# A change to a kernel

A Trainium2 kernel in raw Bass. Each change is traced through the code before it is run; then its result is given, and at the end why.

## The inputs

The reference program's inputs, by name, type and shape:

~~~text
x: float32 [8, 512, 1024]
cond_2048: float32 [8, 1024]
L0_cond_Wq: float32 [16, 512, 32]
L0_cond_Wk: float32 [16, 512, 32]
L0_cond_Wv: float32 [16, 512, 32]
L0_cond_Wo: float32 [512, 512]
L1_cond_coupling: float32 [1024, 1024]
L1_cond_bias: float32 [1024]
~~~

## The kernel

This version passes the check below.

~~~python
import concourse.bass as bass
from concourse import mybir
from contextlib import ExitStack
import struct
F32 = mybir.dt.float32
F16 = mybir.dt.float16
I32 = mybir.dt.int32
ALU = mybir.AluOpType
ACT = mybir.ActivationFunctionType
AX = mybir.AxisListType
P = 128
B = 8
T = 512
N = 1024
NC = N // P
KT = T // P
DK = 32
VROW = 2 * DK
COLS = NC * B
BANK = 512
NBANK = 8
HALVES = N // BANK
TILES = BANK // P
MASKED = -1e30
DT, EPS, ALPHA, BETA, CLAMP = 0.01, 0.08, 0.7, 0.8, 20.0
SHIFT = ALPHA / BETA
STAGES = 4
STEPS = T
RISE = DT / 2 * EPS
STEP = [DT / 2, DT / 2, DT, DT / 6]
THIRD = 5592405 / 2 ** 24
G1 = [1 - BETA * RISE, 1.0, 0.0]
G2 = [1 - BETA * RISE * G1[0], -BETA * RISE * G1[1], 1.0]
G3 = [1 - 2 * BETA * RISE * G2[0], -2 * BETA * RISE * G2[1], -2 * BETA * RISE * G2[2]]
P_SUM = [(k == 0) + 2 * G1[k] + 2 * G2[k] + G3[k] for k in range(3)]
Q_SUM = [-DT * RISE * G2[0], 1 - DT * RISE * G2[1], 2 - DT * RISE * G2[2]]
def single(x):
    return struct.unpack("f", struct.pack("f", x))[0]
CURVE = single(-STEP[3] / 3)
OFFSET = single((STEP[3] + THIRD) / CURVE)
Q_STEP = [single(THIRD * Q_SUM[1]), single(Q_SUM[2] / Q_SUM[1])]
Q_KEPT = 1 - THIRD - Q_STEP[0] - Q_STEP[0] * Q_STEP[1] - (CURVE * OFFSET - STEP[3] - THIRD)
P_ALL = 1 + P_SUM[1] + P_SUM[2]
Y_PART = single(1 + DT * RISE * G1[1])
CHUNKS = [(0, 3), (3, 8)]
NCH = len(CHUNKS)
ORDER = [(0, 0), (0, 1), (1, 0), (1, 1)]
PARTS = 2
FIRST, REST = range(PARTS)
SQ = 32
STRIPS = P // SQ
ROWS = PARTS * B
PE_STAGES = 2
UNROLLED = 2
TANH_EXP = 12
TANH_SCALE = 2.0 ** TANH_EXP
COUP_EXP = 14
UNIT_EXP = TANH_EXP + COUP_EXP
FORECASTS = [1.0, 1.5, 2.0]
DRIVE_LOADS = 8
MATRICES = 4
FILLED = MATRICES + 8
STORE_STEPS = 32
def build(nc, x, x_pt, cond, cond_p, wq, wk, wv, wo, coupling_t, bias_p, out_pt):
    ctx = ExitStack()
    with ctx:
        def sb(name, shape, dt=F32):
            return ctx.enter_context(nc.sbuf_tensor(name, shape, dt))
        def sem(name):
            return ctx.enter_context(nc.semaphore(name))
        drive = sb("drive", [P, T + 3, COLS])
        steps = drive[:, 1:1 + T, :]
        drive_cols = drive[:, :, :].rearrange("p t c -> p (t c)")
        coup = sb("coup", [P, NC, PARTS, STRIPS, NC, SQ], F16)
        tanh_parts = sb("tanh_parts", [P, 2, NC, ROWS], F16)
        xb = sb("xb", [P, KT, N])
        w_qkv = sb("w_qkv", [P, KT, 3 * DK])
        q_aug = sb("q_aug", [P, N])
        k_aug = sb("k_aug", [P, N])
        head_t = sb("head_t", [P, BANK])
        wo_sum = sb("wo_sum", [P, T])
        mask_v = sb("mask_v", [P, N])
        mask_bc = mask_v[0:DK + 1, :]
        v_t = mask_v[VROW:VROW + DK, :]
        v_sb = sb("v_sb", [P, NC, DK])
        stack_sum = v_sb[:, 0:STRIPS, :]
        probs = sb("probs", [P, 2, N])
        probs_t = sb("probs_t", [P, NC, BANK])
        neg_max = sb("neg_max", [P, NC])
        row_sum = sb("row_sum", [P, NC])
        inv_sum = sb("inv_sum", [P, NC])
        row_scale = sb("row_scale", [P, NC])
        ident = sb("ident", [P, P])
        stack = sb("stack", [P, P // DK, DK])
        ones_row = sb("ones_row", [1, P])
        col_max = sb("col_max", [P, NC])
        all_max = sb("all_max", [P, 1])
        top = sb("top", [1, 1])
        power = sb("power", [P, 1])
        inv_power = sb("inv_power", [P, 1])
        coup_scale = sb("coup_scale", [P, 1])
        cond_sb = sb("cond_sb", [P, NC, B])
        bias_sb = sb("bias_sb", [P, NC])
        xb_cols = xb[:, :, :].rearrange("p c n -> p (c n)")
        turned_sums = xb_cols[:, 0:NC * SQ].rearrange("p (c r) -> p c r", r=SQ)
        states = iter(range(NC * SQ, KT * N, COLS))
        def state():
            first = next(states)
            return xb_cols[:, first:first + COLS]
        units = state()
        unit = units[:, 0:len(FORECASTS)]
        inv_unit = units[:, 4:5]
        bounds = units[:, 8:12]
        q_st = [state() for s in range(STAGES)]
        q_raw = state()
        tanh_sb = state()
        square = state()
        square0 = state()
        cubic = state()
        base = state()
        z = state()
        z2 = state()
        z3 = state()
        z_first_part = state()
        forecast = state()
        drive_step = state()
        less_q = state()
        tanh_hat = state()
        p_st = state()
        p_raw = state()
        bias_b = state()
        drive_b = [state() for k in range(2)]
        drive_p = state()
        g0 = state()
        y = state()
        y_less = state()
        q_share = state()
        q_part = state()
        q_sum = [state() for k in range(3)]
        p_sum = [state() for k in range(4)]
        z_rest = state()
        ps = ctx.enter_context(nc.psum_tensor("ps", [P, NBANK, BANK], F32))
        score_ps = [ps[:, 0:2, :].rearrange("p a n -> p (a n)"), ps[:, 2:4, :].rearrange("p a n -> p (a n)")]
        turn_ps = [ps[:, 4, :], ps[:, 5, :]]
        head_ps = [ps[:, 6, :], ps[:, 2, :]]
        out_ps = [ps[:, 7, :], ps[:, 6, :]]
        wo_ps = ps[:, 6, :]
        qkv_ps = score_ps[0]
        small_ps = ps[:, 7, :]
        coup_loaded = [sem(f"coup_loaded{c}") for c in range(NC)]
        consts_loaded = sem("consts_loaded")
        wo_loaded = sem("wo_loaded")
        drive_loaded = sem("drive_loaded")
        x_loaded = sem("x_loaded")
        mask_loaded = sem("mask_loaded")
        stored = sem("stored")
        pool_ready = sem("pool_ready")
        stack_ready = sem("stack_ready")
        wo_summed = sem("wo_summed")
        wo_ready = sem("wo_ready")
        maxes_ready = sem("maxes_ready")
        max_turned = sem("max_turned")
        top_ready = sem("top_ready")
        max_spread = sem("max_spread")
        scale_ready = sem("scale_ready")
        unit_ready = sem("unit_ready")
        coup_high = sem("coup_high")
        coup_low = sem("coup_low")
        setup = sem("setup")
        qkv_done = sem("qkv_done")
        q_ready = sem("q_ready")
        k_ready = sem("k_ready")
        v_copied = sem("v_copied")
        mask_row_ready = sem("mask_row_ready")
        v_turned = sem("v_turned")
        v_ready = sem("v_ready")
        scores_done = sem("scores_done")
        max_ready = sem("max_ready")
        probs_ready = sem("probs_ready")
        turned = [sem("turned0"), sem("turned1")]
        turned_copied = [sem("turned_copied0"), sem("turned_copied1")]
        head_done = sem("head_done")
        head_ready = sem("head_ready")
        inv_ready = sem("inv_ready")
        row_scale_ready = sem("row_scale_ready")
        out_done = sem("out_done")
        out_added = sem("out_added")
        product_done = [sem(f"product_done{j}") for j in range(NCH)]
        product_turned = [sem(f"product_turned{j}") for j in range(NCH)]
        q_next = [sem(f"q_next{j}") for j in range(NCH)]
        tanh_ready = [sem(f"tanh_ready{j}") for j in range(NCH)]
        parts_ready = [sem(f"parts_ready{j}") for j in range(NCH)]
        start_ready = sem("start_ready")
        start_done = sem("start_done")
        start_hat = sem("start_hat")
        start_turned = sem("start_turned")
        forecast_ready = sem("forecast_ready")
        hat_ready = sem("hat_ready")
        square_ready = sem("square_ready")
        cubic_ready = sem("cubic_ready")
        q_share_ready = sem("q_share_ready")
        z_ready = sem("z_ready")
        q_part_ready = sem("q_part_ready")
        side_ready = sem("side_ready")
        traced = sem("traced")
        def cols(t, blocks):
            return t[:, B * blocks[0]:B * blocks[1]]
        def by_block(t, blocks):
            return cols(t, blocks).rearrange("p (c b) -> p c b", b=B)
        def product(stage, j):
            w = CHUNKS[j][1] - CHUNKS[j][0]
            return ps[:, NCH * (stage % 2) + j, 0:w * SQ]
        def turned_sum(j, part):
            return turned_sums[:, CHUNKS[j][0]:CHUNKS[j][1], B * part:B * (part + 1)]
        def first_sums():
            return turned_sums[:, :, B * FIRST:B * (FIRST + 1)]
        def all_blocks(t):
            return t.rearrange("p (c b) -> p c b", b=B)
        def tanh_part(parity, j, part):
            return tanh_parts[:, parity, CHUNKS[j][0]:CHUNKS[j][1], B * part:B * (part + 1)]
        def coup_stage(c):
            first = T - (NC - c) * N // COLS
            return steps[:, first:first + N // COLS, :].rearrange("p t c -> p (t c)")
        def coup_strip(c, g):
            return coup_stage(c).rearrange("p (c g i) -> p g c i", g=STRIPS, i=SQ)[:, g, :, :]
        def wait_if_any(engine, semaphore, count):
            if not (isinstance(count, int) and count == 0):
                engine.wait_ge(semaphore, count)
        block = ctx.enter_context(nc.Block())
        @block.sync
        def _(sp):
            for i, w in enumerate((wq, wk, wv)):
                sp.dma_start(w_qkv[:, :, DK * i:DK * (i + 1)],
                             w.rearrange("(c p) d -> p c d", p=P)).then_inc(consts_loaded, 16)
            sp.dma_start(cond_sb[:, :, :], cond_p).then_inc(consts_loaded, 16)
            sp.dma_start(bias_sb[:, :], bias_p).then_inc(consts_loaded, 16)
            def load(b):
                wait_if_any(sp, qkv_done, b)
                sp.dma_start(xb[:, :, :], x[bass.ds(b, 1), :, :].rearrange("o (c p) n -> p (o c) n", p=P))\
                  .then_inc(x_loaded, 16)
                wait_if_any(sp, k_ready, b)
                wait_if_any(sp, mask_row_ready, b)
                sp.dma_start(mask_bc[:, :], cond[bass.ds(b, 1), :].broadcast_to([DK + 1, N]))\
                  .then_inc(mask_loaded, 16)
            load(0)
            for c in range(NC):
                sp.dma_start(coup_stage(c), coupling_t[P * c:P * (c + 1), :]).then_inc(coup_loaded[c], 16)
            for i in range(DRIVE_LOADS):
                if i == DRIVE_LOADS - DRIVE_LOADS // 4:
                    sp.wait_ge(coup_high, NC)
                    sp.wait_ge(coup_low, NC)
                s = slice(i * T // DRIVE_LOADS, (i + 1) * T // DRIVE_LOADS)
                sp.dma_start(steps[:, s, :], x_pt[:, s, :]).then_inc(drive_loaded, 16)
            with sp.Fori(1, B) as b:
                load(b)
            with sp.Fori(0, T // STORE_STEPS) as i:
                sp.wait_ge(traced, i * STORE_STEPS + (1 + STORE_STEPS))
                sp.dma_start(out_pt[:, bass.ds(i * STORE_STEPS, STORE_STEPS), :],
                             steps[:, bass.ds(i * STORE_STEPS, STORE_STEPS), :]).then_inc(stored, 16)
            sp.wait_ge(stored, 16 * (T // STORE_STEPS))
        @block.gpsimd
        def _(pool):
            nc.gpsimd.memset(ident[:, :], 0.0).then_inc(pool_ready, 1)
            pool.wait_ge(pool_ready, 1)
            nc.gpsimd.memset(stack[:, :, :], 0.0).then_inc(pool_ready, 1)
            pool.wait_ge(pool_ready, 2)
            nc.gpsimd.affine_select(out=ident[:, :], in_=ident[:, :], compare_op=ALU.not_equal, fill=1.0,
                                    base=0, pattern=[[-1, P]], channel_multiplier=1).then_inc(pool_ready, 1)
            pool.wait_ge(pool_ready, 3)
            nc.gpsimd.affine_select(out=stack[:, :, :], in_=stack[:, :, :], compare_op=ALU.not_equal,
                                    fill=1.0, base=0, pattern=[[-DK, P // DK], [-1, DK]],
                                    channel_multiplier=1).then_inc(pool_ready, 1)
            fills = [(wo_sum[:, :], 0.0), (ones_row[:, :], 1.0), (head_t[:, :], 0.0),
                     (q_aug[:, :], 0.0), (k_aug[:, :], 0.0), (q_aug[DK:DK + 1, :], 1.0),
                     (drive[:, 0, :], 0.0), (drive[:, 1 + T:3 + T, :], 0.0)]
            for i, (buffer, value) in enumerate(fills):
                pool.wait_ge(pool_ready, 4 + i)
                nc.gpsimd.memset(buffer, value).then_inc(pool_ready, 1)
        @block.scalar
        def _(act):
            act.dma_start(probs[:, :, :].rearrange("p a (c n) -> p (a c) n", n=T),
                          wo.rearrange("(c p) n -> p c n", p=P)).then_inc(wo_loaded, 16)
            def copy_turned(b, t):
                act.wait_ge(turned[1], b * NC + (t + 1))
                q0 = P * (t % TILES)
                if t % TILES == 0:
                    wait_if_any(act, head_done, b * HALVES + t // TILES)
                nc.scalar.activation(probs_t[:, 4:8, q0:q0 + P],
                                     turn_ps[1].rearrange("p (k q) -> p k q", q=P), ACT.Copy)\
                  .then_inc(turned_copied[1], 1)
            def copy_q_v(b):
                act.wait_ge(qkv_done, b + 1)
                nc.scalar.activation(q_aug[0:DK, :], qkv_ps[0:DK, :], ACT.Copy).then_inc(q_ready, 1)
                nc.scalar.activation(v_t[:, :], qkv_ps[2 * DK:3 * DK, :], ACT.Copy).then_inc(v_copied, 1)
            def copy_head(b, half):
                act.wait_ge(head_done, b * HALVES + (half + 1))
                wait_if_any(act, out_done, b * NC + TILES * half)
                nc.scalar.activation(head_t[:, :], head_ps[half], ACT.Copy).then_inc(head_ready, 1)
            def attend(b, more):
                for t in range(NC):
                    act.wait_ge(max_ready, b * NC + (t + 1))
                    if t < 2:
                        wait_if_any(act, turned[1], b * NC)
                    else:
                        act.wait_ge(turned[1], b * NC + (t - 1))
                    nc.scalar.activation(probs[:, t % 2, :], score_ps[t % 2], ACT.Exp,
                                         bias=neg_max[:, t:t + 1],
                                         accum_out=row_sum[:, t:t + 1]).then_inc(probs_ready, 1)
                    if t == TILES + 1:
                        copy_head(b, 0)
                    if t >= 1:
                        copy_turned(b, t - 1)
                if more:
                    copy_q_v(b + 1)
                copy_turned(b, NC - 1)
                copy_head(b, 1)
            act.wait_ge(pool_ready, FILLED)
            copy_q_v(0)
            act.wait_ge(scale_ready, 1)
            for c in range(NC):
                for g in range(STRIPS):
                    last = nc.scalar.activation(coup[:, c, 0, g, :, :], coup_strip(c, g), ACT.Copy,
                                                scale=coup_scale[:, 0:1])
                last.then_inc(coup_high, 1)
            attend(0, True)
            with act.Fori(1, B - 1) as b:
                attend(b, True)
            attend(B - 1, False)
            def tanh(q, j, count):
                act.wait_ge(q_next[j], count)
                nc.scalar.activation(cols(tanh_sb, CHUNKS[j]), cols(q, CHUNKS[j]), ACT.Tanh, scale=unit_of[1.0])\
                  .then_inc(tanh_ready[j], 1)
            def first_part_as_now(parity, j, count):
                act.wait_ge(tanh_ready[j], count)
                nc.scalar.activation(tanh_part(parity, j, FIRST), by_block(tanh_sb, CHUNKS[j]), ACT.Copy,
                                     scale=TANH_SCALE).then_inc(parts_ready[j], 1)
            def forecast_tanh(factor, forecasts, made):
                act.wait_ge(parts_ready[NCH - 1], act.snap(made * PARTS))
                act.wait_ge(forecast_ready, forecasts)
                nc.scalar.activation(tanh_hat[:, :], forecast[:, :], ACT.Tanh, scale=unit_of[factor])\
                  .then_inc(hat_ready, 1)
            def first_part_from_forecast(parity, forecasts, made):
                act.wait_ge(hat_ready, forecasts)
                act.wait_ge(parts_ready[NCH - 1], act.snap(made * PARTS))
                for j in range(NCH):
                    nc.scalar.activation(tanh_part(parity, j, FIRST), by_block(tanh_hat, CHUNKS[j]), ACT.Copy,
                                         scale=TANH_SCALE).then_inc(parts_ready[j], 1)
            unit_of = {}
            act.wait_ge(unit_ready, 1)
            for i, factor in enumerate(FORECASTS):
                unit_of[factor] = act.alloc_register(f"unit{i}")
                act.load(unit_of[factor], unit[0:1, i:i + 1].bitcast(I32))
            for j in range(NCH):
                tanh(q_st[0], j, 1)
            for j in range(NCH):
                act.wait_ge(tanh_ready[j], 1)
                nc.scalar.activation(tanh_part(1, j, FIRST), by_block(tanh_sb, CHUNKS[j]), ACT.Copy,
                                     scale=TANH_SCALE).then_inc(start_ready, 1)
            for j in range(NCH):
                first_part_as_now(0, j, 1)
            nc.scalar.activation(square[:, :], q_st[0][:, :], ACT.Square, scale=unit_of[1.0]).then_inc(square_ready, 1)
            nc.scalar.activation(tanh_hat[:, :], q_st[0][:, :], ACT.Tanh, scale=unit_of[1.0]).then_inc(start_hat, 1)
            act.wait_ge(start_hat, 1)
            act.wait_ge(start_done, 1)
            act.wait_ge(parts_ready[NCH - 1], PARTS)
            for j in range(NCH):
                nc.scalar.activation(tanh_part(1, j, FIRST), by_block(tanh_hat, CHUNKS[j]), ACT.Copy,
                                     scale=TANH_SCALE).then_inc(parts_ready[j], 1)
            with act.Fori(1, 1 + STAGES * STEPS, STAGES * UNROLLED) as now:
                for u in range(STAGES * UNROLLED):
                    s = u % STAGES
                    following = (s + 1) % STAGES
                    parity = following % 2
                    made = act.snap(now + 1)
                    q = q_st[following] if following else q_raw
                    for j in range(NCH):
                        tanh(q, j, made)
                    if following == 0:
                        act.wait_ge(side_ready, now)
                    nc.scalar.activation(square[:, :], q_st[following][:, :], ACT.Square, scale=unit_of[1.0]).then_inc(square_ready, 1)
                    if following % 2 == 1:
                        forecast_tanh(2.0 if following == 1 else 1.5, act.snap(made >> 1), made)
                    first_part_from_forecast(1 - parity, act.snap(made >> 1), made)
                    if s == 0:
                        nc.scalar.activation(q_share[:, :], q_st[0][:, :], ACT.Copy, scale=Q_KEPT)\
                          .then_inc(q_share_ready, STAGES)
                        nc.scalar.activation(q_part[:, :], q_st[1][:, :], ACT.Copy, scale=1 - Y_PART)\
                          .then_inc(q_part_ready, STAGES)
                    now = made
        @block.tensor
        def _(pe):
            pe.wait_ge(stack_ready, 1)
            pe.wait_ge(wo_loaded, 16)
            wo_rows = probs[:, :, :].rearrange("p a (c n) -> p (a c) n", n=T)
            for c in range(KT):
                last = nc.tensor.matmul(wo_ps, stack_sum[:, :, :].rearrange("p g d -> p (g d)"), wo_rows[:, c, :],
                                        start=(c == 0), stop=(c == KT - 1))
            last.then_inc(wo_summed, 1)
            def scores(b, t):
                if t == 1:
                    wait_if_any(pe, probs_ready, b * NC)
                    wait_if_any(pe, head_ready, b * HALVES)
                if t >= 2:
                    pe.wait_ge(probs_ready, b * NC + (t - 1))
                for h in range(HALVES):
                    last = nc.tensor.matmul(score_ps[t % 2][:, BANK * h:BANK * (h + 1)],
                                            q_aug[:, P * t:P * (t + 1)], k_aug[:, BANK * h:BANK * (h + 1)],
                                            start=True, stop=True)
                last.then_inc(scores_done, 1)
            def turn(b, t):
                pe.wait_ge(probs_ready, b * NC + (t + 1))
                for h in range(2):
                    if t == 0 and h == 0:
                        pe.wait_ge(v_ready, b + 1)
                    elif t == 0:
                        wait_if_any(pe, turned_copied[h], b * NC)
                    else:
                        pe.wait_ge(turned_copied[h], b * NC + t)
                    for k in range(4):
                        kb = 4 * h + k
                        last = nc.tensor.transpose(turn_ps[h][:, P * k:P * (k + 1)],
                                                   probs[:, t % 2, P * kb:P * (kb + 1)], ident[:, :])
                    last.then_inc(turned[h], 1)
            def head(b, half):
                for h in range(2):
                    pe.wait_ge(turned_copied[h], b * NC + TILES * (half + 1))
                if half == 0:
                    wait_if_any(pe, out_added, b * NC)
                for k in range(NC):
                    g = k % STRIPS
                    last = nc.tensor.matmul(head_ps[half][DK * g:DK * (g + 1), :], v_sb[:, k, :], probs_t[:, k, :],
                                            start=(k < STRIPS), stop=(k >= NC - STRIPS),
                                            tile_position=(0, DK * g), skip_group_check=True)
                last.then_inc(head_done, 1)
            def output(done, t):
                pe.wait_ge(head_ready, done * HALVES + (t // TILES + 1))
                if t >= 2:
                    pe.wait_ge(out_added, done * NC + (t - 1))
                q0 = P * (t % TILES)
                nc.tensor.matmul(out_ps[t % 2], head_t[:, q0:q0 + P], wo_sum[:, :], start=True, stop=True)\
                  .then_inc(out_done, 1)
            def project(b):
                pe.wait_ge(x_loaded, b * 16 + 16)
                if not isinstance(b, int) or b > 0:
                    pe.wait_ge(probs_ready, b * NC - 1)
                for h in range(HALVES):
                    for c in range(KT):
                        last = nc.tensor.matmul(qkv_ps[0:3 * DK, BANK * h:BANK * (h + 1)], w_qkv[:, c, :],
                                                xb[:, c, BANK * h:BANK * (h + 1)],
                                                start=(c == 0), stop=(c == KT - 1))
                last.then_inc(qkv_done, 1)
            def attend(b, more):
                pe.wait_ge(v_copied, b + 1)
                wait_if_any(pe, turned_copied[0], b * NC)
                pe.wait_ge(q_ready, b + 1)
                pe.wait_ge(k_ready, b + 1)
                pe.wait_ge(mask_row_ready, b + 1)
                scores(b, 0)
                for c in range(NC):
                    last = nc.tensor.transpose(turn_ps[0][:, DK * c:DK * (c + 1)],
                                               v_t[:, P * c:P * (c + 1)],
                                               ident[VROW:VROW + DK, VROW:VROW + DK])
                last.then_inc(v_turned, 1)
                for t in range(1, NC):
                    scores(b, t)
                    if t == TILES + 1:
                        head(b, 0)
                    turn(b, t - 1)
                    if t <= TILES and not (isinstance(b, int) and b == 0):
                        output(b - 1, TILES + t - 1)
                    if t > TILES + 1:
                        output(b, t - TILES - 2)
                if more:
                    project(b + 1)
                turn(b, NC - 1)
                for t in range(2, TILES):
                    output(b, t)
                head(b, 1)
            pe.wait_ge(consts_loaded, 16 * 5)
            project(0)
            pe.wait_ge(maxes_ready, 2)
            pe.wait_ge(pool_ready, FILLED)
            nc.tensor.transpose(small_ps[0:1, 0:P], all_max[:, :], ident[:, :]).then_inc(max_turned, 1)
            pe.wait_ge(top_ready, 1)
            nc.tensor.matmul(small_ps[:, 0:1], ones_row[:, :], top[:, :], start=True, stop=True)\
              .then_inc(max_spread, 1)
            pe.wait_ge(wo_ready, 1)
            attend(0, True)
            with pe.Fori(1, B - 1) as b:
                attend(b, True)
            attend(B - 1, False)
            for t in range(TILES, NC):
                output(B - 1, t)
            def products(s, kj, j, begins, ends):
                n0, n1 = CHUNKS[j]
                for k in range(*CHUNKS[kj]):
                    for part in range(PARTS):
                        for g in range(STRIPS):
                            last = nc.tensor.matmul(
                                product(s, j)[SQ * g:SQ * g + ROWS, :],
                                tanh_parts[:, s % 2, k, :],
                                coup[:, k, part, g, n0:n1, :].rearrange("p c i -> p (c i)"),
                                start=begins and k == CHUNKS[kj][0] and part == 0,
                                stop=ends and k == CHUNKS[kj][1] - 1 and part == PARTS - 1,
                                tile_position=(0, SQ * g), skip_group_check=True)
                return last
            pe.wait_ge(start_ready, NCH + 1)
            for kj, j in ORDER:
                last = products(1, kj, j, kj == 0, kj == NCH - 1)
            last.then_inc(start_done, 1)
            with pe.Fori(PARTS, PARTS * (1 + STAGES * STEPS), PARTS * PE_STAGES) as parts:
                for s in range(PE_STAGES):
                    seen = [False] * NCH
                    left = [NCH] * NCH
                    for place, (kj, j) in enumerate(ORDER):
                        if not seen[kj]:
                            pe.wait_ge(parts_ready[kj], parts)
                            seen[kj] = True
                        left[j] -= 1
                        last = products(s, kj, j, left[j] == NCH - 1, left[j] == 0)
                        if left[j] == 0:
                            last.then_inc(product_done[j], 1)
                        if place == len(ORDER) // 2:
                            after = pe.snap(parts + PARTS)
                    parts = after
        @block.vector
        def _(dve):
            V = nc.vector
            def axpy(out, a, factor, c, op1=ALU.add):
                return V.scalar_tensor_tensor(out=out, in0=a, scalar=factor, in1=c, op0=ALU.mult, op1=op1)
            dve.wait_ge(pool_ready, MATRICES)
            for g in range(STRIPS):
                last = V.tensor_reduce(stack_sum[:, g, :], stack[:, :, :].rearrange("p i d -> p d i"), AX.X, ALU.add)
            last.then_inc(stack_ready, 1)
            dve.wait_ge(wo_summed, 1)
            dve.wait_ge(pool_ready, MATRICES + 1)
            V.tensor_copy(wo_sum[:, :], wo_ps).then_inc(wo_ready, 1)
            def row_max(b, t):
                dve.wait_ge(scores_done, b * NC + (t + 1))
                V.tensor_reduce(neg_max[:, t:t + 1], score_ps[t % 2], AX.X, ALU.max, negate=True)\
                 .then_inc(max_ready, 1)
            def copy_turned_low(b, t):
                dve.wait_ge(turned[0], b * NC + (t + 1))
                q0 = P * (t % TILES)
                if t % TILES == 0:
                    wait_if_any(dve, head_done, b * HALVES + t // TILES)
                V.tensor_copy(probs_t[:, 0:4, q0:q0 + P], turn_ps[0].rearrange("p (k q) -> p k q", q=P))\
                 .then_inc(turned_copied[0], 1)
            def scale_rows(b, half):
                r = slice(TILES * half, TILES * (half + 1))
                dve.wait_ge(probs_ready, b * NC + TILES * (half + 1))
                V.reciprocal(inv_sum[:, r], row_sum[:, r]).then_inc(inv_ready, 1)
                dve.wait_ge(inv_ready, b * HALVES + (half + 1))
                V.tensor_tensor(row_scale[:, r].rearrange("p (c o) -> p c o", o=1),
                                inv_sum[:, r].rearrange("p (c o) -> p c o", o=1),
                                cond_sb[:, r, bass.ds(b, 1)], ALU.mult).then_inc(row_scale_ready, 1)
            def add_output(done, t):
                dve.wait_ge(out_done, done * NC + (t + 1))
                dve.wait_ge(row_scale_ready, done * HALVES + (t // TILES + 1))
                column = steps[:, :, bass.ds(done + B * t, 1)].rearrange("p t o -> p (t o)")
                axpy(column, out_ps[t % 2], row_scale[:, t:t + 1], column).then_inc(out_added, 1)
            dve.wait_ge(consts_loaded, 16 * 5)
            dve.wait_ge(pool_ready, FILLED)
            def scale_k(b):
                dve.wait_ge(qkv_done, b + 1)
                dve.wait_ge(mask_loaded, b * 16 + 16)
                axpy(k_aug[0:DK, :], qkv_ps[DK:2 * DK, :], DK ** -0.5, mask_bc[0:DK, :], ALU.mult)\
                    .then_inc(k_ready, 1)
                V.tensor_scalar(k_aug[DK:DK + 1, :], mask_bc[DK:DK + 1, :], -MASKED, MASKED, ALU.mult, ALU.add)\
                 .then_inc(mask_row_ready, 1)
            def attend(b, more):
                dve.wait_ge(v_turned, b + 1)
                V.tensor_copy(v_sb[:, :, :].rearrange("p c d -> p (c d)"), turn_ps[0][:, 0:NC * DK])\
                 .then_inc(v_ready, 1)
                for t in range(NC):
                    row_max(b, t)
                    if t >= 1:
                        copy_turned_low(b, t - 1)
                    if 1 <= t <= TILES and not (isinstance(b, int) and b == 0):
                        add_output(b - 1, TILES + t - 1)
                    if t == TILES + 1:
                        scale_rows(b, 0)
                    if t > TILES + 1:
                        if isinstance(b, int) and b == 0:
                            dve.wait_ge(drive_loaded, 16 * DRIVE_LOADS)
                        add_output(b, t - TILES - 2)
                if more:
                    scale_k(b + 1)
                copy_turned_low(b, NC - 1)
                for t in range(2, TILES):
                    add_output(b, t)
                scale_rows(b, 1)
            for c in range(NC):
                dve.wait_ge(coup_loaded[c], 16)
                last = V.tensor_reduce(col_max[:, c:c + 1], coup_stage(c), AX.X, ALU.max,
                                       apply_absolute_value=True)
            last.then_inc(maxes_ready, 1)
            dve.wait_ge(maxes_ready, 1)
            V.tensor_reduce(all_max[:, :], col_max[:, :], AX.X, ALU.max).then_inc(maxes_ready, 1)
            scale_k(0)
            dve.wait_ge(max_turned, 1)
            V.tensor_reduce(top[:, :], small_ps[0:1, 0:P], AX.X, ALU.max).then_inc(top_ready, 1)
            dve.wait_ge(max_spread, 1)
            V.tensor_scalar(all_max[:, :], small_ps[:, 0:1], 2.0 ** -64, 2.0 ** 100, ALU.max, ALU.min)\
             .then_inc(setup, 1)
            dve.wait_ge(setup, 1)
            V.tensor_scalar(power[:, :].bitcast(I32), all_max[:, :].bitcast(I32), 0x7f800000, None,
                            ALU.bitwise_and).then_inc(setup, 1)
            dve.wait_ge(setup, 2)
            V.reciprocal(inv_power[:, :], power[:, :]).then_inc(setup, 1)
            dve.wait_ge(setup, 3)
            V.tensor_scalar(coup_scale[:, :], inv_power[:, :], 2.0 ** COUP_EXP, None, ALU.mult)\
             .then_inc(scale_ready, 1)
            dve.wait_ge(scale_ready, 1)
            for c in range(NC):
                dve.wait_ge(coup_high, c + 1)
                for g in range(STRIPS):
                    last = V.scalar_tensor_tensor(out=coup[:, c, 1, g, :, :], in0=coup_strip(c, g),
                                                  scalar=coup_scale[:, 0:1], in1=coup[:, c, 0, g, :, :],
                                                  op0=ALU.mult, op1=ALU.subtract)
                last.then_inc(coup_low, 1)
            attend(0, True)
            with dve.Fori(1, B - 1) as b:
                attend(b, True)
            attend(B - 1, False)
            for t in range(TILES, NC):
                add_output(B - 1, t)
            for i, factor in enumerate(FORECASTS):
                last = V.tensor_scalar(unit[:, i:i + 1], power[:, :], factor * 2.0 ** -UNIT_EXP, None, ALU.mult)
            last.then_inc(unit_ready, 1)
            last = V.tensor_scalar(inv_unit[:, :], inv_power[:, :], 2.0 ** UNIT_EXP, None, ALU.mult)
            for i, bound in enumerate([-CLAMP, CLAMP, -CLAMP - SHIFT, CLAMP - SHIFT]):
                last = V.tensor_scalar(bounds[:, i:i + 1], inv_power[:, :], 2.0 ** UNIT_EXP, single(bound),
                                       ALU.mult, ALU.mult)
            last.then_inc(setup, 1)
            V.memset(ps[:, 0:2 * NCH, :].rearrange("p a n -> p (a n)"), 0.0)
            V.memset(tanh_parts[:, 1, :, B * REST:B * (REST + 1)], 0.0).then_inc(start_ready, 1)
            dve.wait_ge(setup, 4)
            V.tensor_scalar(q_st[0][:, :], cond_sb[:, :, :].rearrange("p c b -> p (c b)"), inv_unit[:, 0:1], None,
                            ALU.mult)
            V.tensor_scalar(p_st[:, :], cond_sb[:, :, :].rearrange("p c b -> p (c b)"), -SHIFT, inv_unit[:, 0:1],
                            ALU.add, ALU.mult)
            V.memset(z[:, :], 0.0).then_inc(setup, 1)
            dve.wait_ge(setup, 5)
            for c in range(NC):
                last = V.tensor_scalar(cols(y, (c, c + 1)), cols(z, (c, c + 1)), bias_sb[:, c:c + 1],
                                       -SHIFT, ALU.add, ALU.add)
            last.then_inc(setup, 1)
            dve.wait_ge(setup, 6)
            for j in range(NCH):
                V.engine_nop().then_inc(q_next[j], 1)
            V.tensor_scalar(bias_b[:, :], y[:, :], inv_unit[:, 0:1], None, ALU.mult).then_inc(setup, 1)
            dve.wait_ge(setup, 7)
            axpy(drive_b[1][:, :], steps[:, 1, :], inv_unit[:, 0:1], bias_b[:, :])
            axpy(drive_b[0][:, :], steps[:, 0, :], inv_unit[:, 0:1], bias_b[:, :]).then_inc(setup, 1)
            dve.wait_ge(setup, 8)
            V.tensor_tensor(drive_p[:, :], drive_b[0][:, :], p_st[:, :], ALU.subtract).then_inc(setup, 1)
            def turn_product(s, j, now):
                dve.wait_ge(product_done[j], now)
                V.transpose(turned_sums[:, CHUNKS[j][0]:CHUNKS[j][1], :].rearrange("p c r -> p (c r)"),
                            product(s, j)).then_inc(product_turned[j], 1)
            def q_of(s, j, now):
                dve.wait_ge(product_turned[j], now)
                out = q_st[s + 1] if s + 1 < STAGES else q_raw
                axpy(by_block(out, CHUNKS[j]), turned_sum(j, REST), STEP[s],
                     by_block(base, CHUNKS[j])).then_inc(q_next[j], 1)
            def rest_of(parity, j, made):
                dve.wait_ge(tanh_ready[j], made)
                axpy(tanh_part(parity, j, REST), by_block(tanh_sb, CHUNKS[j]), TANH_SCALE,
                     tanh_part(1 - parity, j, FIRST), ALU.subtract).then_inc(parts_ready[j], 1)
            def cubic_of(stage, made):
                dve.wait_ge(square_ready, made)
                V.scalar_tensor_tensor(out=cubic[:, :], in0=square[:, :], scalar=-3.0 if stage < 3 else OFFSET,
                                       in1=q_st[stage][:, :], op0=ALU.add, op1=ALU.mult)\
                 .then_inc(cubic_ready, 1)
            def base_of(stage, made):
                dve.wait_ge(cubic_ready, made)
                axpy(base[:, :], cubic[:, :], -STEP[stage] / 3 if stage < 3 else CURVE, z_first_part[:, :])
            def with_first_part(stage, out, z_of_stage, made):
                dve.wait_ge(z_ready, made)
                return axpy(all_blocks(out), first_sums(), STEP[stage], all_blocks(z_of_stage))
            def z_of_first():
                return axpy(z[:, :], drive_p[:, :], DT / 2, q_st[0][:, :]).then_inc(z_ready, 1)
            def z_of_second():
                axpy(z2[:, :], g0[:, :], -DT / 2 * RISE, z[:, :]).then_inc(z_ready, 1)
            def y_of():
                axpy(y[:, :], drive_p[:, :], DT / Y_PART, q_st[0][:, :]).then_inc(side_ready, 1)
            def y_less_g0():
                axpy(y_less[:, :], g0[:, :], -DT * RISE * G1[0] / Y_PART, y[:, :])
            def z_of_third(now):
                dve.wait_ge(q_part_ready, now)
                axpy(z3[:, :], y_less[:, :], Y_PART, q_part[:, :]).then_inc(z_ready, 1)
            def q_sum_g0():
                axpy(q_sum[0][:, :], g0[:, :], Q_SUM[0] / (DT / 2), drive_p[:, :])
            def q_sum_r1():
                axpy(q_sum[1][:, :], q_sum[0][:, :], DT / 2 / Q_SUM[1], q_st[1][:, :]).then_inc(side_ready, 1)
            def q_sum_r2(now):
                dve.wait_ge(side_ready, now)
                axpy(q_sum[2][:, :], q_st[2][:, :], Q_STEP[1], q_sum[1][:, :])
            def z_without_last(now):
                dve.wait_ge(q_share_ready, now)
                axpy(z_rest[:, :], q_sum[2][:, :], Q_STEP[0], q_share[:, :]).then_inc(z_ready, 1)
            def forecast_third(made):
                dve.wait_ge(q_next[NCH - 1], made)
                axpy(forecast[:, :], q_st[0][:, :], -0.5, q_st[1][:, :]).then_inc(forecast_ready, 1)
            def drive_step_of(now_at):
                V.tensor_tensor(drive_step[:, :], drive_b[1 - now_at][:, :], drive_b[now_at][:, :], ALU.subtract)
            def less_q_of():
                axpy(less_q[:, :], drive_step[:, :], DT, q_st[0][:, :], ALU.subtract)
            def forecast_first(made):
                dve.wait_ge(q_next[NCH - 1], made)
                axpy(forecast[:, :], less_q[:, :], 1 / 3, q_st[3][:, :]).then_inc(forecast_ready, 1)
            def g0_of():
                axpy(g0[:, :], p_st[:, :], -BETA, q_st[0][:, :])
            def p_sum_g0():
                axpy(p_sum[0][:, :], g0[:, :], P_SUM[0] / P_ALL, q_st[0][:, :], ALU.subtract)
            def p_sum_r1():
                axpy(p_sum[1][:, :], q_st[1][:, :], P_SUM[1] / P_ALL, p_sum[0][:, :])
            def p_sum_q2():
                axpy(p_sum[2][:, :], q_st[2][:, :], P_SUM[2] / P_ALL, p_sum[1][:, :])
            def p_sum_q3(made):
                dve.wait_ge(q_next[NCH - 1], made)
                axpy(p_sum[3][:, :], q_st[3][:, :], 1 / P_ALL, p_sum[2][:, :]).then_inc(side_ready, 1)
            def p_next(now):
                dve.wait_ge(side_ready, now)
                axpy(p_raw[:, :], p_sum[3][:, :], DT / 6 * EPS * P_ALL, p_st[:, :])
            def clip_p():
                V.tensor_scalar(p_st[:, :], p_raw[:, :], bounds[:, 2:3], bounds[:, 3:4], ALU.max, ALU.min)
            def look_ahead(into, at):
                axpy(drive_b[into][:, :], drive_cols[:, bass.ds(at, COLS)], inv_unit[:, 0:1], bias_b[:, :])
            def drive_less_p(now_at):
                V.tensor_tensor(drive_p[:, :], drive_b[now_at][:, :], p_st[:, :], ALU.subtract)
            def clip_q(made):
                dve.wait_ge(q_next[NCH - 1], made)
                V.tensor_scalar(q_st[0][:, :], q_raw[:, :], bounds[:, 0:1], bounds[:, 1:2], ALU.max, ALU.min)\
                 .then_inc(side_ready, 1)
            def trace(at):
                at = drive_cols[:, bass.ds(at, COLS)]
                axpy(at, q_st[0][:, :], unit[:, 0:1], at).then_inc(traced, 1)
            dve.wait_ge(setup, 9)
            z_of_first()
            for j in range(NCH):
                dve.wait_ge(start_ready, NCH + 1)
                rest_of(0, j, 1)
            cubic_of(0, 1)
            dve.wait_ge(start_done, 1)
            for j in range(NCH):
                last = V.transpose(turned_sums[:, CHUNKS[j][0]:CHUNKS[j][1], :].rearrange("p c r -> p (c r)"),
                                   product(1, j))
            last.then_inc(start_turned, 1)
            dve.wait_ge(start_turned, 1)
            with_first_part(0, z_first_part, z, 1).then_inc(setup, 1)
            dve.wait_ge(setup, 10)
            base_of(0, 1)
            axpy(g0[:, :], p_st[:, :], -BETA, q_st[0][:, :]).then_inc(setup, 1)
            dve.wait_ge(setup, 11)
            drive_step_of(0)
            def until_rest(s, now_at, now):
                following = (s + 1) % STAGES
                parity = following % 2
                made = after(now)
                turn_product(s, 0, now)
                if s == 0:
                    y_of()
                if s == 1:
                    trace((now - 2) * (COLS // STAGES))
                if s == 2:
                    p_sum_q2()
                if s == 3:
                    look_ahead(now_at, (now + 2 * STAGES) * (COLS // STAGES))
                q_of(s, 0, now)
                if s == 0:
                    z_of_second()
                if s == 1:
                    z_of_third(now)
                if s == 2:
                    z_without_last(now)
                if s == 3:
                    clip_p()
                turn_product(s, 1, now)
                rest_of(parity, 0, made)
                q_of(s, 1, now)
                if s == 0:
                    y_less_g0()
                    q_sum_g0()
                if s == 1:
                    q_sum_r1()
                if s == 2:
                    p_sum_q3(made)
                if s == 3:
                    drive_less_p(1 - now_at)
                    clip_q(made)
                rest_of(parity, 1, made)
                if s == 0:
                    forecast_third(made)
                    with_first_part(1, z_first_part, z2, made)
                return made
            def after_rest(s, now_at, made):
                if s == 0:
                    cubic_of(1, made)
                    p_sum_g0()
                    base_of(1, made)
                if s == 1:
                    with_first_part(2, z_first_part, z3, made)
                    p_sum_r1()
                    cubic_of(2, made)
                    q_sum_r2(made - 1)
                    base_of(2, made)
                    less_q_of()
                if s == 2:
                    forecast_first(made)
                    with_first_part(3, z_first_part, z_rest, made)
                    cubic_of(3, made)
                    p_next(made - 1)
                    base_of(3, made)
                if s == 3:
                    dve.wait_ge(side_ready, made - 1)
                    z_of_first()
                    g0_of()
                    with_first_part(0, z_first_part, z, made)
                    cubic_of(0, made)
                    drive_step_of(1 - now_at)
                    base_of(0, made)
            def after(now):
                return now + 1 if isinstance(now, int) else dve.snap(now + 1)
            def stage(s, now_at, now):
                made = until_rest(s, now_at, now)
                after_rest(s, now_at, made)
                return made
            between = [((u + 1) % STAGES, (u + 1) // STAGES % 2) for u in range(STAGES * UNROLLED - 1)]
            made = until_rest(0, 0, 1)
            with dve.Fori(2, 2 + STAGES * (STEPS - UNROLLED), STAGES * UNROLLED) as now:
                after_rest(0, 0, now)
                for s, now_at in between:
                    now = stage(s, now_at, now)
                until_rest(0, 0, now)
            now = 2 + STAGES * (STEPS - UNROLLED)
            after_rest(0, 0, now)
            for s, now_at in between:
                now = stage(s, now_at, now)
            trace(STEPS * COLS)
def kernel(x, cond_2048, L0_cond_Wq, L0_cond_Wk, L0_cond_Wv, L0_cond_Wo, L1_cond_coupling, L1_cond_bias):
    import numpy as np
    import concourse.bacc as bacc
    from concourse.bass_utils import run_bass_kernel_spmd
    x, cond, coupling, bias = (np.asarray(a) for a in (x, cond_2048, L1_cond_coupling, L1_cond_bias))
    arrays = {
        "x": x,
        "x_pt": x.reshape(B, T, NC, P).transpose(3, 1, 2, 0).reshape(P, T, COLS),
        "cond": cond,
        "cond_p": cond.reshape(B, NC, P).transpose(2, 1, 0),
        "wq": np.asarray(L0_cond_Wq)[1],
        "wk": np.asarray(L0_cond_Wk)[1],
        "wv": np.asarray(L0_cond_Wv)[1],
        "wo": np.asarray(L0_cond_Wo),
        "coupling_t": coupling.T,
        "bias_p": bias.reshape(NC, P).T,
    }
    arrays = {k: np.ascontiguousarray(a) for k, a in arrays.items()}
    nc = bacc.Bacc("TRN2", target_bir_lowering=False, num_devices=1,
                   dynamic_dma_scratch_size=1024)
    args = [nc.dram_tensor(f"in_{k}", a.shape, mybir.dt.from_np(a.dtype), kind="ExternalInput").ap()
            for k, a in arrays.items()]
    out = nc.dram_tensor("out_pt", (P, T, COLS), F32, kind="ExternalOutput").ap()
    build(nc, *args, out)
    r = run_bass_kernel_spmd(nc, [{f"in_{k}": a for k, a in arrays.items()}], core_ids=[0])
    got = np.asarray(r.results[0]["out_pt"])
    return np.ascontiguousarray(got.reshape(P, T, NC, B).transpose(3, 1, 2, 0).reshape(B, T, N))
~~~

## The check

Each version is built for the chip and then run in the instruction-level simulator with its race detector on. The run must end, and the outputs must be finite and agree with the reference within bounds. A version can fail by a data race, a semaphore race, a deadlock, NaN or inf, wrong values, a read of memory that it has not written, or a refusal by the build. The simulator fills memory that was never written with NaN and refuses most reads of bytes that still belong to an earlier tile.

## Change 1, to the kernel above

~~~diff
--- before.py
+++ after.py
@@ -622,9 +622,6 @@
             attend(0, True)
             with dve.Fori(1, B - 1) as b:
                 attend(b, True)
-            attend(B - 1, False)
-            for t in range(TILES, NC):
-                add_output(B - 1, t)
             for i, factor in enumerate(FORECASTS):
                 last = V.tensor_scalar(unit[:, i:i + 1], power[:, :], factor * 2.0 ** -UNIT_EXP, None, ALU.mult)
             last.then_inc(unit_ready, 1)
@@ -633,8 +630,7 @@
                 last = V.tensor_scalar(bounds[:, i:i + 1], inv_power[:, :], 2.0 ** UNIT_EXP, single(bound),
                                        ALU.mult, ALU.mult)
             last.then_inc(setup, 1)
-            V.memset(ps[:, 0:2 * NCH, :].rearrange("p a n -> p (a n)"), 0.0)
-            V.memset(tanh_parts[:, 1, :, B * REST:B * (REST + 1)], 0.0).then_inc(start_ready, 1)
+            V.memset(tanh_parts[:, 1, :, B * REST:B * (REST + 1)], 0.0)
             dve.wait_ge(setup, 4)
             V.tensor_scalar(q_st[0][:, :], cond_sb[:, :, :].rearrange("p c b -> p (c b)"), inv_unit[:, 0:1], None,
                             ALU.mult)
@@ -650,6 +646,13 @@
             for j in range(NCH):
                 V.engine_nop().then_inc(q_next[j], 1)
             V.tensor_scalar(bias_b[:, :], y[:, :], inv_unit[:, 0:1], None, ALU.mult).then_inc(setup, 1)
+            attend(B - 1, False)
+            V.memset(ps[:, 0:2, :].rearrange("p a n -> p (a n)"), 0.0)
+            V.memset(ps[:, 3, :], 0.0)
+            add_output(B - 1, TILES)
+            V.memset(head_ps[1], 0.0).then_inc(start_ready, 1)
+            for t in range(TILES + 1, NC):
+                add_output(B - 1, t)
             dve.wait_ge(setup, 7)
             axpy(drive_b[1][:, :], steps[:, 1, :], inv_unit[:, 0:1], bias_b[:, :])
             axpy(drive_b[0][:, :], steps[:, 0, :], inv_unit[:, 0:1], bias_b[:, :]).then_inc(setup, 1)
~~~

### Trace

1. The diff, in order.
 - Hunk 1 removes `attend(B - 1, False)` and the four `add_output(B - 1, t)` for t = 4..7 from before the `unit` writes on the vector queue.
 - Hunk 2 drops the memset of PSUM banks 0 to 3 and takes `start_ready` off the `tanh_parts` memset.
 - Hunk 3 puts `attend(B - 1, False)` after the `bias_b` write. Memsets of banks 0-1, bank 3 and `head_ps[1]` (bank 2, now raising `start_ready`) follow, with the add_outputs around the last one, all before `dve.wait_ge(setup, 7)`.

2. Are the early writes into `xb` safe? `unit`, `inv_unit`, `q_st[0]`, `y` and `bias_b` lie in `xb_cols`, which PE reads in `project`. The last projection is `project(7)`, issued in attend(6). DVE's attend(6, True) runs `scale_k(7)`, which waits `qkv_done` >= 8. Every read of `xb` has ended by then. Closed.

3. Can the moved setup block? Its waits are `setup` 4, 5 and 6. The count is 3 after `inv_power` and the max ops; `bounds` makes 4, the z memset 5, `y` 6 and `bias_b` 7. All are DVE's own increments, so no cycle forms. ACT and PE wait only longer for attend(7).

4. Banks 0, 1 and 3: who still uses them? ACT's Exp for t = 6 and 7 reads banks 0-1 and 2-3. `scale_rows(7, 1)` ends attend and waits `probs_ready` >= 7*8+8 = 64, so both Exps have completed, and PE's scores before them. After that PE writes 4, 5, 6, 7 and, in `head(7, 1)`, bank 2. With `more` False there is no further projection into 0-1. No collision.

5. Bank 2: `head(7, 1)` writes it and ACT's `copy_head(7, 1)` reads it, raising `head_ready` to 16. PE's output t = 4 waits `head_ready` >= 7*2+2 = 16, then raises `out_done` to 61. `add_output(7, 4)` waits for 61, and the memset follows it. The copy is over before bank 2 is cleared.

6. `start_ready`: PE waits for 3, two from ACT and one from DVE's last memset. The memsets of `tanh_parts`, banks 0-1 and bank 3 precede it on one queue, and the Trainium skill's PSUM page calls the VectorE queue strict FIFO. PE's `products(1, ...)` writes banks 2 and 3 only after that, while the remaining add_outputs read banks 6 and 7. ACT may start its tanh sooner: `q_next` is 1 already, and `q_st[0]` was written before the `setup` 6 wait. Its targets, `tanh_sb` and `tanh_parts` FIRST, are untouched by add_output.

7. Output counts: PE's output t = 6 waits `out_added` >= 61 and t = 7 waits 62; adds 4 and 5 supply them. The order of adds is unchanged, so nothing stalls.

8. What follows the last add? `add_output(7, 7)` does `axpy(column, out_ps[t % 2], row_scale[:, t:t + 1], column)` with column `steps[:, :, 63]`. Next come `dve.wait_ge(setup, 7)` and `axpy(drive_b[1][:, :], steps[:, 1, :], ...)`, which reads columns 0..63 of step 1, column 63 included. Does the wait order this pair? `setup` reached 7 with `bias_b`, issued before attend(7), so it can pass while the add is in flight.

9. Is there another wait that does? DVE never waits on `out_added`. PE's output 7 waited for `out_added` 62, which covers adds up to t = 5, and DVE's wait on `out_done` 64 carries that back. Adds t = 6 and t = 7 (columns 55 and 63) have no completion ordered before the read. Formerly the `setup` waits 4 to 7 were met by increments issued after the last add, so they covered it; the move took that cover away.

10. Does the DVE queue itself order a write before the next read? The Trainium skill's VectorE page says its DRAIN does not make a same-engine read-after-write safe, and that the tail of a just-written tile was read stale. Elsewhere this code separates dependent DVE instructions by waits, such as `dve.wait_ge(setup, 8)` before `drive_p`. The reading of `steps[:, 0, :]` one instruction later overlaps the same columns.

11. Weighing: PSUM banks, `xb` reuse and counts hold. One pair, `add_output(7, 7)` against the `drive_b[1]` read of `steps[:, 1, :]`, has no ordering on any schedule, and the race detector should report it before values matter. The forecast is a data race in `drive`.

Verdict before the run: it fails with a data race (chance of passing: 10 in 100).

### Result

The version failed with a data race.

~~~text
RaceCondition: Single-core race (core 0)
READ(drive) without proper synchronization with prior op WRITE(drive) which is DVE instruction #324, but this READ is only synchronized with DVE instructions through #323.
Prior Instruction I-1969 : DVE TensorScalarPtr wait:S[row_scale_ready]>=16 out=[dt.float32@drive_set+119:[[32960, 128], [64, 512]]] in=[dt.float32@ps_set+3584:[[4096, 128], [1, 512]], dt.float32@row_scale_set+6:[[8, 128], [1, 1]], dt.float32@drive_set+119:[[32960, 128], [64, 512]]] op0=AluOpType.mult reverse0=False op1=AluOpType.add reverse1=False apply_transpose=False is_tensor_scalar_addr=False is_scalar_tensor_tensor=True is_tensor_tensor_scan=False negate_second_output=False  update:S[out_added]++1
Current Instruction I-1974 : DVE TensorScalarPtr wait:S[setup]>=7 out=[dt.float32@xb_set+1728:[[4096, 128], [1, 64]]] in=[dt.float32@drive_set+128:[[32960, 128], [1, 64]], dt.float32@xb_set+260:[[4096, 128], [1, 1]], dt.float32@xb_set+1600:[[4096, 128], [1, 64]]] op0=AluOpType.mult reverse0=False op1=AluOpType.add reverse1=False apply_transpose=False is_tensor_scalar_addr=False is_scalar_tensor_tensor=True is_tensor_tensor_scan=False negate_second_output=False 
~~~

## Trying a fix

Steps 8 and 9 found this fault. In the message, I-1969 at drive_set+119 is `add_output(7, 6)`, column 64 + 55, DVE #324; I-1974 reads from drive_set+128 behind `setup` >= 7. A wait counting all 64 `out_added` increments covers both open adds.

~~~diff
--- before.py
+++ after.py
@@ -654,4 +654,5 @@
             for t in range(TILES + 1, NC):
                 add_output(B - 1, t)
+            dve.wait_ge(out_added, B * NC)
             dve.wait_ge(setup, 7)
             axpy(drive_b[1][:, :], steps[:, 1, :], inv_unit[:, 0:1], bias_b[:, :])
~~~

`out_added` rises once per add, so B * NC = 64 is reached only when `add_output(7, 7)` completes; both `drive_b` reads then follow every add. The last adds need PE outputs 6 and 7, which wait for counts 61 and 62 from adds already issued, so no cycle forms. `setup` 7 still covers `bias_b`. The remaining risk is a race hidden behind the first, around the moved memsets, but their waits hold when recounted. Chance of passing: 90 in 100.

The patched version passed the check.

The pass confirms that waiting for the 64 `out_added` increments orders both `drive_b` reads behind the adds; the patched version was not run on a chip. It cures the fault. In the try, "column 64 + 55" is an offset into a row of `drive`, not a column of a step: the add writes column 55 of each step. Issuing `bias_b` after the adds would also mend it, undoing one moved line; no run tested that.

## Why change 1 failed

The message gives the rule: a later DVE read needs synchronization with the earlier DVE write. The VectorE page agrees that DRAIN gives none. Before the change, the `setup` increments 4 to 7 came after all adds. Now they come before `attend(B - 1, False)`, so `dve.wait_ge(setup, 7)` says nothing of the adds t = 6 and t = 7. Chip harm is not settled: for a tile of many columns that page measured a stale tail, whereas here the overlap is at the first elements of 512-element writes, and add 7 stands after add 6.

The trace in hindsight. The forecast of the failure was right. Step 9 decided it: it found "`out_added` 62, which covers adds up to t = 5", leaving t = 6 and t = 7 open, exactly the message's "through #323". Step 11 is false in "One pair, `add_output(7, 7)`": the message names the t = 6 add, and both adds lack ordering before both `drive_b` reads. Its reader, `drive_b[1]`, is right. The other counts hold on recounting: `setup` 7, `probs_ready` 64, `head_ready` 16, `out_done` 61, `start_ready` 3. The patched version keeps the moved memsets and setup and passes, which agrees with steps 2 to 7.

To carry over. When a block is moved past semaphore increments on the same engine, check whether a later wait on that semaphore was also ordering the block's writes before their reader, and count which of its last writes another engine's waits still cover.
